# A change to a kernel

A Trainium2 kernel in raw Bass. Each change is traced through the code before it is run; then its result is given, and at the end why.

## The inputs

From the reference program:

~~~python
kernel_name = 'mk_flamingo_gated_d1_seqx_r4_1e1a6c'
~~~

The reference program's inputs, by name, type and shape:

~~~text
x: float32 [8, 256, 512]
ctx_2048: float32 [8, 256, 512]
g_xattn: float32 [1]
g_ffn: float32 [1]
L0_xattn_theta_w: float32 [128, 256]
L0_xattn_theta_b: float32 [128]
L0_xattn_phi_w: float32 [128, 256]
L0_xattn_phi_b: float32 [128]
L0_xattn_g_w: float32 [128, 256]
L0_xattn_g_b: float32 [128]
L0_xattn_ln_gamma: float32 [128, 512]
L0_xattn_ln_beta: float32 [128, 512]
L0_xattn_out_w: float32 [256, 128]
L0_xattn_out_b: float32 [256]
L0_ffn_w1: float32 [2048, 512]
L0_ffn_w2: float32 [2048, 512]
L0_ffn_w3: float32 [512, 2048]
~~~

## The kernel

This version passes the check below. Parts that the changes do not touch are left out, as marked.

~~~python
from contextlib import ExitStack
import concourse.bass as bass
from concourse import mybir
F32 = mybir.dt.float32
BF16 = mybir.dt.bfloat16
F32R = mybir.dt.float32r
ALU = mybir.AluOpType
ACT = mybir.ActivationFunctionType
AX_X = mybir.AxisListType.X
P = 128
ROUND = 1.5 * 2.0 ** 23
LN_EPS = 1e-5
RMS_EPS = 1e-6
QUANT_EPS = 1e-5
QMAX = 127.0
def wait_apart(eng, sem, value, passed):
    eng.wait_ge(sem, value)
    eng.sem_inc(passed, 1)
class Tally:
    def __init__(self, sem):
        self.sem, self.n, self.moved = sem, 0, 0
    def inc(self, ins):
        ins.then_inc(self.sem, 1)
        self.n += 1
    def value(self):
        return self.moved + self.n
    def wait(self, eng):
        eng.wait_ge(self.sem, self.value())
    def enter(self, turns, per_turn):
        self.moved, self.start, self.per_turn = turns * per_turn, self.n, per_turn
    def leave(self, total_turns):
        assert self.n - self.start == self.per_turn, (self.n, self.start, self.per_turn)
        self.moved = 0
        self.n = self.start + self.per_turn * total_turns
def gated_cross_attention_bitffn(nc, x, ctx_in, gates_in, biases_in, theta_wt, phi_wt, g_wt, gamma, beta, out_wt, w1t, w2t, w3t,
                                 out):
    B, D, T = x.shape
    L = theta_wt.shape[1]
    FF = w1t.shape[1]
    DH = D // P
    TC = T // P
    NT = B * DH
    KI = T // P
    KF = FF // P
    FC = FF // 512
    WCOLS = KI * FF
    WCH = WCOLS // 4
    WAB = WCOLS // 8
# ... lines 49 to 54 left out
    with ExitStack() as ctx:
        def sb(name, shape, dt=F32):
            return ctx.enter_context(nc.sbuf_tensor(name, shape, dt))
        def ps(name, shape, dt=F32):
            return ctx.enter_context(nc.psum_tensor(name, shape, dt))
        def sem(name):
            return ctx.enter_context(nc.semaphore(name))
        stage = sb("stage", [P, 2 * WCOLS])
        wq = sb("wq", [P, 3 * WCOLS], BF16)
        x2 = sb("x2", [P, NT * T])
        x_sb = sb("x_sb", [P, 2, DH, T])
# ... lines 66 to 70 left out
        prob = sb("prob", [P, TC, T])
        probT = sb("probT", [P, TC, T])
        hn = sb("hn", [P, T])
        theta_w = sb("theta_w", [P, DH, L])
        phi_w = sb("phi_w", [P, DH, L])
        g_w = sb("g_w", [P, DH, L])
        out_w = sb("out_w", [P, D])
        gam = sb("gam", [P, T])
        bet = sb("bet", [P, T])
        biases = sb("biases", [P, 3 + DH])
        gates = sb("gates", [P, 2])
        tg = sb("tg", [P, 2])
        ident = sb("ident", [P, P])
        identb = sb("identb", [P, P], BF16)
        avg = sb("avg", [P, P])
        rnd = sb("rnd", [P, 1])
        neghalf = sb("neghalf", [P, 2])
        xst = sb("xst", [P, DH, 6])
        xmv = sb("xmv", [P, DH, 2])
        xnm = sb("xnm", [P, DH])
        xve = sb("xve", [P, DH])
        xrs = sb("xrs", [P, DH])
        nmax = sb("nmax", [P, TC])
        esum = sb("esum", [P, TC])
        rsum = sb("rsum", [P, TC])
        tst = sb("tst", [P, 6])
        tmv = sb("tmv", [P, 2])
        tsc = sb("tsc", [P, 8])
        wsum = sb("wsum", [P, 8])
        wpart = sb("wpart", [P, 1])
        wmt = sb("wmt", [P, 1])
# ... lines 102 to 111 left out
        dq = sb("dq", [P, 2])
        S1 = WCOLS
        h_sb = [stage[:, k * FF:(k + 1) * FF] for k in range(2)]
        hT_sb = stage[:, 2 * FF:2 * FF + FF // 2].bitcast(BF16)
        hq = stage[:, 3 * FF:3 * FF + FF // 2].bitcast(BF16)
        y_sb = stage[:, S1:S1 + 2 * T].rearrange("p (k t) -> p k t", k=2)
        xq = stage[:, S1 + 2 * T:S1 + 3 * T].bitcast(BF16)
        xT = stage[:, S1 + 3 * T:S1 + 4 * T].bitcast(BF16)
        sil = stage[:, S1 + 4 * T:S1 + 6 * T].rearrange("p (k t) -> p k t", k=2)
# ... lines 121 to 133 left out
        b_xT = banks[7]
        (consts_loaded, ident_made, gates_ready, xvar_ready, xrstd_ready, xn_ready, xc_made, proj_done, th_ready,
         ph_ready, g_ready, sc_done, smax_ready, exp_done, rsum_ready, pnorm_ready, pT_done, pT_ready,
         tx_done, lmean_ready, mu_done, dev_ready, var_done, txvar_ready, txrstd_ready, gam_done,
         hn_ready, z_ready, out_done, x2_ready, wabs_done, wpart_ready, wtot_done, winv_ready, wround_done,
         wq_done) = [sem(n) for n in (
            "consts_loaded", "ident_made", "gates_ready", "xvar_ready", "xrstd_ready", "xn_ready", "xc_made",
            "proj_done", "th_ready", "ph_ready", "g_ready", "sc_done", "smax_ready", "exp_done", "rsum_ready",
            "pnorm_ready", "pT_done", "pT_ready", "tx_done", "lmean_ready", "mu_done", "dev_ready",
            "var_done", "txvar_ready", "txrstd_ready", "gam_done", "hn_ready", "z_ready", "out_done",
            "x2_ready", "wabs_done", "wpart_ready", "wtot_done", "winv_ready", "wround_done", "wq_done")]
        x_loaded = [sem(f"x_loaded{s}") for s in range(2)]
        c_loaded = [sem(f"c_loaded{s}") for s in range(2)]
        w_loaded = [sem(f"w_loaded{c}") for c in range(4)]
        small_loaded, proj_w_loaded = sem("small_loaded"), sem("proj_w_loaded")
        (fvar_ready, y_ready, frstd_ready, fms_ready, fr_ready, fqs_ready, xq_ready, xt_done, xT_ready, up1_done, up2_done,
         sil_done, hm_done, sq_done, hms_ready, hr_ready, qs_ready, hq_ready, hT_done, hTa_ready,
         hTb_ready, dn_done, xo_ready) = [sem(n) for n in (
            "fvar_ready", "y_ready", "frstd_ready", "fms_ready", "fr_ready", "fqs_ready", "xq_ready", "xt_done", "xT_ready",
            "up1_done", "up2_done", "sil_done", "hm_done", "sq_done", "hms_ready", "hr_ready", "qs_ready",
            "hq_ready", "hT_done", "hTa_ready", "hTb_ready", "dn_done", "xo_ready")]
        xo_free = [sem(f"xo_free{k}") for k in range(2)]
        dve_chain, pool_chain = sem("dve_chain"), sem("pool_chain")
        s12_ready = sem("s12_ready")
        xnm_ready = sem("xnm_ready")
        waits_passed = sem("waits_passed")
        last_hq_ready = sem("last_hq_ready")
        wclip_done = sem("wclip_done")
        thl_ready, phl_ready = sem("thl_ready"), sem("phl_ready")
        NSMALL, NPROJ, NCONST = 2, 3, 3
        block = ctx.enter_context(nc.Block())
        @block.sync
        def _(sp):
            def load_batch(b):
                s = b % 2
                if b >= 2:
                    sp.wait_ge(xc_made, 2 * (b - 1))
                    sp.wait_ge(xn_ready, 2 * (b - 1))
                    sp.wait_ge(proj_done, 3 * (b - 2) + 1)
                sp.dma_start(x_sb[:, s], x_v[b]).then_inc(x_loaded[s], 16)
                sp.dma_start(c_sb[:, s], c_v[b]).then_inc(c_loaded[s], 16)
            def load_weight(k, quarters=range(4)):
                n = w_views[k].shape[1] // 4
                for c in quarters:
                    if k >= 1:
                        sp.wait_ge(w_loaded[c], 16 * k)
                    if k == 2:
                        sp.wait_ge(wq_done, c + 1)
                    dst = stage[:, (k % 2) * WCOLS + c * WCH:(k % 2) * WCOLS + (c + 1) * WCH]
                    sp.dma_start(dst.rearrange("p (k f) -> p k f", k=n), w_views[k][:, n * c:n * (c + 1), :])\
                        .then_inc(w_loaded[c], 16)
            for k in range(2):
                sp.sem_inc(xo_free[k], 16)
            load_batch(0)
            for dst, src in ((gam[:, :], gamma), (bet[:, :], beta), (out_w[:, :], out_wt)):
                sp.dma_start(dst, src).then_inc(consts_loaded, 16)
            load_batch(1)
            load_weight(0)
# ... lines 192 to 200 left out
            def store(t, k):
                sp.wait_ge(xo_ready, t + 1)
                sp.dma_start(out_v[:, bass.ds(t, 1), :], xo[:, k:k + 1, :]).then_inc(xo_free[k], 16)
            with sp.Fori(0, NT // 2) as u:
                store(2 * u, 0)
                store(2 * u + 1, 1)
            for k in range(2):
                sp.wait_ge(xo_free[k], 16 * (NT // 2 + 1))
        @block.gpsimd
        def _(pool):
            link = Tally(pool_chain)
            nc.gpsimd.memset(ident[:, :], 0.0).then_inc(ident_made, 1)
            nc.gpsimd.memset(identb[:, :], 0.0).then_inc(ident_made, 1)
            nc.gpsimd.memset(avg[:, :], 1.0 / P).then_inc(ident_made, 1)
            nc.gpsimd.memset(neghalf[:, :], -0.5).then_inc(ident_made, 1)
            nc.gpsimd.memset(rnd[:, :], ROUND).then_inc(ident_made, 1)
            pool.wait_ge(ident_made, 5)
            for m in (ident, identb):
                nc.gpsimd.affine_select(out=m[:, :], in_=m[:, :], compare_op=ALU.not_equal, fill=1.0, base=0,
                                        pattern=[[-1, P]], channel_multiplier=1).then_inc(ident_made, 1)
            def inv_root(dst, src, ready, n, done):
                pool.wait_ge(ready, n)
                nc.gpsimd.tensor_tensor(dst, src, neghalf[:, 0:src.shape[1]], ALU.pow).then_inc(done, 1)
            def residual(b, s, turn):
                pool.wait_ge(x_loaded[s], 16 * turn)
                pool.wait_ge(c_loaded[s], 16 * turn)
                for o in range(DH):
                    at = x2[:, (2 * b + o) * T:(2 * b + o + 1) * T]
                    nc.gpsimd.tensor_scalar(at, c_sb[:, s, o], biases[:, 3 + o:4 + o], tg[:, 0:1], ALU.add, ALU.mult)\
                        .then_inc(pool_chain, 1)
                    link.n += 1
                    link.wait(pool)
                    nc.gpsimd.tensor_tensor(at, at, x_sb[:, s, o], ALU.add).then_inc(xc_made, 1)
            def weight_round(k, chunks):
                for c in chunks:
                    if c == 0:
                        wait_apart(pool, winv_ready, k + 1, waits_passed)
                    src = stage[:, (k % 2) * WCOLS + c * WCH:(k % 2) * WCOLS + (c + 1) * WCH]
                    nc.gpsimd.tensor_scalar(src, src, winv[:, 0:1], ROUND, ALU.mult, ALU.add).then_inc(wround_done, 1)
            def x_norm(b, s):
                for o in range(DH):
                    nc.gpsimd.tensor_scalar(xn[:, o], x_sb[:, s, o], xnm[:, o:o + 1], xrs[:, o:o + 1],
                                            ALU.add, ALU.mult).then_inc(xn_ready, 1)
            def tx_root(i):
                inv_root(tsc[:, 5:6], tsc[:, 4:5], txvar_ready, i + 1, txrstd_ready)
            def normalise(i, chunks):
                if chunks[0] == 0:
                    wait_apart(pool, rsum_ready, i + 1, waits_passed)
                for c in chunks:
                    nc.gpsimd.tensor_scalar(prob[:, c], prob[:, c], rsum[:, c:c + 1], 1.0, ALU.mult, ALU.mult)\
                        .then_inc(pnorm_ready, 1)
            def step(i, s, turn, before=True, weight=None):
                inv_root(xrs[:, :], xve[:, :], xvar_ready, i + 2, xrstd_ready)
                if weight is not None and s == 1:
                    weight_round(weight, (0, 1))
                pool.wait_ge(xrstd_ready, i + 2)
                wait_apart(pool, proj_done, 3 * i + 3, waits_passed)
                x_norm(i + 1, 1 - s)
                if weight is not None and s == 0:
                    weight_round(weight, (2, 3))
                if before:
                    residual(i + 1, 1 - s, turn + s)
                normalise(i, (0,))
                if before:
                    tx_root(i - 1)
                normalise(i, (1, 2, 3))
                if not before:
                    residual(i + 1, 1 - s, turn + s)
            inv_root(xrs[:, :], xve[:, :], xvar_ready, 1, xrstd_ready)
            pool.wait_ge(xrstd_ready, 1)
            x_norm(0, 0)
            pool.wait_ge(gates_ready, 1)
            residual(0, 0, 1)
            step(0, 0, 1, before=False)
# ... lines 275 to 279 left out
            def prep_quant(u):
                wait_apart(pool, fqs_ready, u + 1, waits_passed)
                for k in range(2):
                    nc.gpsimd.tensor_scalar(y_sb[:, k], y_sb[:, k], fsc[:, 11, k:k + 1], ROUND, ALU.mult, ALU.add)\
                        .then_inc(pool_chain, 1)
                    link.n += 1
                if not (isinstance(u, int) and u == 0):
                    wait_apart(pool, xt_done, u, waits_passed)
                wait_apart(pool, pool_chain, link.value(), waits_passed)
                nc.gpsimd.tensor_scalar(xq, y_sb.rearrange("p k t -> p (k t)"), -ROUND, 1.0, ALU.add, ALU.mult)\
                    .then_inc(xq_ready, 1)
            def root_h(t):
                inv_root(hsc[:, 3:4], hsc[:, 2:3], hms_ready, t + 1, hr_ready)
            def hidden_quant(t, k, last=False):
                if not (isinstance(t, int) and t == 0):
                    wait_apart(pool, hT_done, 2 * t, waits_passed)
                wait_apart(pool, qs_ready, t + 1, waits_passed)
                halves = range(1 if last else 2)
                for half in halves:
                    part = h_sb[k][:, half * FF // 2:(half + 1) * FF // 2]
                    nc.gpsimd.tensor_scalar(part, part, hsc[:, 5:6], ROUND, ALU.mult, ALU.add).then_inc(pool_chain, 1)
                    link.n += 1
                for half in halves:
                    wait_apart(pool, pool_chain, link.value() - (len(halves) - 1 - half), waits_passed)
                    nc.gpsimd.tensor_scalar(hq[:, half * FF // 2:(half + 1) * FF // 2],
                                            h_sb[k][:, half * FF // 2:(half + 1) * FF // 2], -ROUND, 1.0,
                                            ALU.add, ALU.mult).then_inc(hq_ready, 1)
            def pair(u, last=False):
                if not last:
                    prep_root(u + 1)
                    if isinstance(u, int) and u == 0:
                        tx_root(B - 1)
                    prep_root_square(u + 1)
                root_h(2 * u)
                hidden_quant(2 * u, 0)
                if not last:
                    prep_quant(u + 1)
                root_h(2 * u + 1)
                hidden_quant(2 * u + 1, 1, last)
            def prep_root(u):
                inv_root(fsc[:, 1], fsc[:, 0], fvar_ready, 2 * u + 2, frstd_ready)
            def prep_root_square(u):
                inv_root(fsc[:, 3], fsc[:, 2], fms_ready, u + 1, fr_ready)
            prep_root(0)
            prep_root_square(0)
            weight_round(B // 2 - 2, (0,))
            prep_quant(0)
            weight_round(B // 2 - 2, (1,))
            tx_root(B - 2)
            normalise(B - 1, range(TC))
            weight_round(B // 2 - 2, (2, 3))
            for c in (2, 3):
                dst = wq[:, 2 * WCOLS + c * WCH:2 * WCOLS + (c + 1) * WCH]
                wait_apart(pool, wround_done, 4 * 2 + c + 1, waits_passed)
                nc.gpsimd.tensor_scalar(dst, stage[:, c * WCH:(c + 1) * WCH], -ROUND, 1.0, ALU.add, ALU.min)\
                    .then_inc(wclip_done, 1)
                wait_apart(pool, wclip_done, 2 * (c - 2) + 1, waits_passed)
                nc.gpsimd.tensor_scalar(dst, dst, 1.0, -1.0, ALU.mult, ALU.max).then_inc(wclip_done, 1)
            pair(0)
            with pool.Fori(1, NT // 2 - 1) as u:
                link.enter(u - 1, 6)
                pair(u)
                link.leave(NT // 2 - 2)
            pair(NT // 2 - 1, last=True)
        @block.scalar
        def _(act):
            for dst, src in ((theta_w, theta_wt), (phi_w, phi_wt), (g_w, g_wt)):
                act.dma_start(dst[:, :, :], src.rearrange("(h p) l -> p h l", p=P)).then_inc(proj_w_loaded, 16)
            act.dma_start(biases[:, :], biases_in).then_inc(small_loaded, 16)
            act.dma_start(gates[:, :], gates_in.rearrange("(a n) -> a n", a=1).to_broadcast([P, 2]))\
                .then_inc(small_loaded, 16)
            act.wait_ge(small_loaded, 16 * NSMALL)
            nc.scalar.activation(tg[:, :], gates[:, :], ACT.Tanh).then_inc(gates_ready, 1)
            def weight_abs(k, c):
                if c % 2 == 0:
                    act.wait_ge(w_loaded[c // 2], 16 * (k + 1))
                if c == 0:
                    if not (isinstance(k, int) and k == 0):
                        wait_apart(act, wpart_ready, k, waits_passed)
                src = stage[:, bass.ds((k % 2) * WCOLS + c * WAB, WAB)]
                nc.scalar.activation(wq[:, bass.ds(k * WCOLS + c * WAB, WAB)], src, ACT.Abs,
                                     accum_out=wsum[:, c:c + 1]).then_inc(wabs_done, 1)
            def center(u, k):
                wait_apart(act, fvar_ready, 2 * u + 2, waits_passed)
                if not (isinstance(u, int) and u == 0):
                    wait_apart(act, xq_ready, u, waits_passed)
                nc.scalar.activation(y_sb[:, k], x2[:, bass.ds((2 * u + k) * T, T)], ACT.Identity,
                                     bias=fsc[:, 12, k:k + 1]).then_inc(y_ready, 1)
            def evac_x(u, bank=b_xT):
                act.wait_ge(xt_done, u + 1)
                nc.scalar.copy(xT, bank[:, :].bitcast(BF16)).then_inc(xT_ready, 1)
            def relu(i):
                act.wait_ge(hn_ready, i + 1)
                nc.scalar.activation(hn[:, :], hn[:, :], ACT.Relu).then_inc(z_ready, 1)
            def evac_p(i, chunks):
                for c in chunks:
                    act.wait_ge(pT_done, 4 * i + c + 1)
                    nc.scalar.copy(probT[:, c], b_pt[c % 2][:, :]).then_inc(pT_ready, 1)
            def i_is_last(i):
                return isinstance(i, int) and i == B - 1
            def step(i, s, before=True, older=True, weight=None):
                half = 4 * (1 - s)
                def piece(n):
                    if weight is not None:
                        weight_abs(weight, half + n)
                act.wait_ge(proj_done, 3 * i + 1)
                nc.scalar.activation(th[:, 0], b_th[:, :], ACT.Identity, bias=biases[:, 0:1]).then_inc(th_ready, 1)
                piece(0)
                act.wait_ge(proj_done, 3 * i + 2)
                nc.scalar.activation(ph[:, 0], b_ph[:, :], ACT.Identity, bias=biases[:, 1:2]).then_inc(ph_ready, 1)
                if older:
                    relu(i - 2)
                if not older:
                    piece(1)
                act.wait_ge(proj_done, 3 * i + 3)
                nc.scalar.copy(gs[:, s], b_gt[:, :]).then_inc(g_ready, 1)
                if older:
                    piece(1)
                if i_is_last(i):
                    center(0, 0)
                    center(0, 1)
                if before:
                    evac_p(i - 1, (0, 1))
                piece(2)
                if before:
                    evac_p(i - 1, (2, 3))
                if i_is_last(i):
                    evac_x(0, banks[5])
                piece(3)
                for c in range(TC):
                    if c == 0 and not (isinstance(i, int) and i == 0):
                        act.wait_ge(rsum_ready, i)
                    act.wait_ge(smax_ready, 4 * i + c + 1)
                    nc.scalar.activation(prob[:, c], b_sc[c][:, :], ACT.Exp, bias=nmax[:, c:c + 1],
                                         accum_out=esum[:, c:c + 1]).then_inc(exp_done, 1)
# ... lines 415 to 421 left out
            def silu(t, k, c, u):
                if c == 0 and k == 0:
                    act.wait_ge(s12_ready, 2 * u + 2)
                act.wait_ge(up1_done, 4 * t + c + 1)
                bank = b_first[c][0] if isinstance(t, int) and t == 0 else b_u1[c % 2]
                nc.scalar.activation(sil[:, c % 2], bank[:, :], ACT.Silu, scale=s12[:, 0, k:k + 1])\
                    .then_inc(sil_done, 1)
            def square(t, k, c):
                act.wait_ge(hm_done, 4 * t + c + 1)
                if c == 0 and not (isinstance(t, int) and t == 0):
                    act.wait_ge(hms_ready, t)
                if c > 0:
                    act.wait_ge(sq_done, 4 * t + c)
                nc.scalar.activation(junk, h_sb[k][:, c * 512:(c + 1) * 512], ACT.Square,
                                     accum_out=ssq[:, c:c + 1]).then_inc(sq_done, 1)
            def evac_h(t):
                for half, ready in enumerate((hTa_ready, hTb_ready)):
                    act.wait_ge(hT_done, 2 * t + 1 + half)
                    nc.scalar.copy(hT_sb[:, half * FF // 2:(half + 1) * FF // 2], b_hT[half][:, :].bitcast(BF16))\
                        .then_inc(ready, 1)
            def tile(t, k, u, before=True, prep=True, first=0):
                if first == 0:
                    silu(t, k, 0, u)
                silu(t, k, 1, u)
                square(t, k, 0)
                silu(t, k, 2, u)
                square(t, k, 1)
                if before:
                    evac_h(t - 1)
                silu(t, k, 3, u)
                square(t, k, 2)
                square(t, k, 3)
                if k == 0 and prep:
                    center(u + 1, 0)
                    center(u + 1, 1)
                if k == 1 and prep:
                    evac_x(u + 1)
            silu(0, 0, 0, 0)
            relu(B - 2)
            silu(0, 0, 1, 0)
            square(0, 0, 0)
            evac_p(B - 1, (0, 1))
            square(0, 0, 1)
            evac_p(B - 1, (2, 3))
            silu(0, 0, 2, 0)
            square(0, 0, 2)
            silu(0, 0, 3, 0)
            relu(B - 1)
            square(0, 0, 3)
            silu(1, 1, 0, 0)
            center(1, 0)
            center(1, 1)
            tile(1, 1, 0, first=1)
            with act.Fori(1, NT // 2 - 1) as u:
                tile(2 * u, 0, u)
                tile(2 * u + 1, 1, u)
            tile(NT - 2, 0, NT // 2 - 1, prep=False)
            tile(NT - 1, 1, NT // 2 - 1, prep=False)
            evac_h(NT - 1)
        @block.vector
        def _(dve):
            link = Tally(dve_chain)
            V = nc.vector
            def x_stats(b, s, turn):
                dve.wait_ge(x_loaded[s], 16 * turn)
                for o in range(DH):
                    link.inc(V.bn_stats(xst[:, o], x_sb[:, s, o]))
            def x_mean(b):
                wait_apart(dve, dve_chain, link.value(), waits_passed)
                for o in range(DH):
                    link.inc(V.bn_aggr(xmv[:, o], xst[:, o]))
                link.wait(dve)
                if not (isinstance(b, int) and b == 0):
                    dve.wait_ge(xn_ready, 2 * b)
                V.tensor_scalar(xnm[:, :], xmv[:, :, 0], -1.0, None, ALU.mult).then_inc(xnm_ready, 1)
                V.tensor_scalar(xve[:, :], xmv[:, :, 1], LN_EPS, None, ALU.add).then_inc(xvar_ready, 1)
            def row_max(i, c):
                dve.wait_ge(sc_done, 4 * i + c + 1)
                V.tensor_reduce(nmax[:, c:c + 1], b_sc[c][:, :], AX_X, ALU.max, negate=True)\
                    .then_inc(smax_ready, 1)
            def weight_scale(k):
                dve.wait_ge(wtot_done, k + 1)
                link.inc(V.tensor_scalar(wmt[:, :], b_st[:, 4:5], 1.0 / WCOLS, QUANT_EPS, ALU.mult, ALU.max))
                link.wait(dve)
                V.tensor_copy(wmean[:, bass.ds(k, 1)], wmt[:, :])
                V.reciprocal(winv[:, :], wmt[:, :]).then_inc(winv_ready, 1)
            def weight_clip(k, c):
                dve.wait_ge(wround_done, 4 * k + c + 1)
                dst = wq[:, bass.ds(k * WCOLS + c * WCH, WCH)]
                src = stage[:, bass.ds((k % 2) * WCOLS + c * WCH, WCH)]
                link.inc(V.tensor_scalar(dst, src, ROUND, 1.0, ALU.subtract, ALU.min))
                link.wait(dve)
                V.tensor_scalar(dst, dst, -1.0, None, ALU.max).then_inc(wq_done, 1)
            def low_part(i, dst, bank, column, high_ready, low_ready):
                dve.wait_ge(high_ready, i + 1)
                V.scalar_tensor_tensor(dst[:, 1], bank[:, :], biases[:, column:column + 1], dst[:, 0],
                                       ALU.add, ALU.subtract).then_inc(low_ready, 1)
            def low_parts(i):
                low_part(i, th, b_th, 0, th_ready, thl_ready)
                low_part(i, ph, b_ph, 1, ph_ready, phl_ready)
            def weight_part(k):
                dve.wait_ge(wabs_done, 8 * k + 8)
                V.tensor_reduce(wpart[:, :], wsum[:, :], AX_X, ALU.add).then_inc(wpart_ready, 1)
            def tx_var(i):
                dve.wait_ge(var_done, i + 1)
                V.tensor_scalar(tsc[:, 4:5], b_st[:, 1:2], LN_EPS, None, ALU.add).then_inc(txvar_ready, 1)
            def tx_norm(i):
                dve.wait_ge(txrstd_ready, i + 1)
                dve.wait_ge(gam_done, i + 1)
                V.scalar_tensor_tensor(hn[:, :], hn[:, :], tsc[:, 5:6], bet[:, :], ALU.mult, ALU.add)\
                    .then_inc(hn_ready, 1)
            def add_out(i):
                for o in range(DH):
                    dve.wait_ge(out_done, 2 * i + o + 1)
                    dve.wait_ge(xc_made, 2 * i + o + 1)
                    at = x2[:, bass.ds((2 * i + o) * T, T)]
                    V.scalar_tensor_tensor(at, b_at[o][:, :], tg[:, 0:1], at, ALU.mult, ALU.add).then_inc(x2_ready, 1)
            def tx_mean(i):
                dve.wait_ge(tx_done, i + 1)
                link.inc(V.bn_stats(tst[:, :], b_gt[:, :]))
                wait_apart(dve, dve_chain, link.value(), waits_passed)
                link.inc(V.bn_aggr(tmv[:, :], tst[:, :]))
                link.wait(dve)
                V.tensor_tensor(tsc[:, 0:1], tmv[:, 0:1], biases[:, 2:3], ALU.add).then_inc(lmean_ready, 1)
            def tx_dev(i):
                dve.wait_ge(mu_done, i + 1)
                link.inc(V.tensor_tensor(tsc[:, 1:2], biases[:, 2:3], b_st[:, 0:1], ALU.subtract))
                link.wait(dve)
                link.inc(V.tensor_tensor(tsc[:, 2:3], tmv[:, 0:1], tsc[:, 1:2], ALU.add))
                link.wait(dve)
                V.scalar_tensor_tensor(tsc[:, 3:4], tsc[:, 2:3], tsc[:, 2:3], tmv[:, 1:2], ALU.mult, ALU.add)\
                    .then_inc(dev_ready, 1)
            def tx_gamma(i):
                if not (isinstance(i, int) and i == 0):
                    dve.wait_ge(out_done, 2 * i)
                V.scalar_tensor_tensor(hn[:, :], b_gt[:, :], tsc[:, 1:2], gam[:, :], ALU.add, ALU.mult)\
                    .then_inc(gam_done, 1)
            def sum_inverse(i):
                dve.wait_ge(exp_done, 4 * i + 4)
                V.reciprocal(rsum[:, :], esum[:, :]).then_inc(rsum_ready, 1)
            def step(i, s, turn, before=True, older=True, weight=None):
                if weight is not None and s == 1:
                    weight_part(weight)
                if s == 0 or not older:
                    x_stats(i + 1, 1 - s, turn + s)
                if older:
                    tx_norm(i - 2)
                if s == 1 and older:
                    x_stats(i + 1, 1 - s, turn + s)
                x_mean(i + 1)
                low_parts(i)
                if weight is not None and s == 0:
                    weight_clip(weight, 1)
                if weight is not None and s == 1:
                    weight_scale(weight)
                if older:
                    add_out(i - 2)
                if weight is not None:
                    weight_clip(weight, (2, 0)[s])
                if before:
                    tx_mean(i - 1)
                row_max(i, 0)
                if before:
                    tx_dev(i - 1)
                row_max(i, 1)
                row_max(i, 2)
                row_max(i, 3)
                if before:
                    tx_var(i - 1)
                    tx_gamma(i - 1)
                sum_inverse(i)
                if weight is not None and s == 0:
                    weight_clip(weight, 3)
# ... lines 595 to 601 left out
            PER = 4 * 2 + 4 * 2 + 1 + 4
# ... lines 603 to 607 left out
            def fix_factors():
                dve.wait_ge(winv_ready, 3)
                link.inc(V.tensor_scalar(fk[:, :], wmean[:, :], 1.0 / QMAX, None, ALU.mult))
                link.wait(dve)
                link.inc(V.tensor_scalar(fk[:, 2:3], fk[:, 2:3], tg[:, 1:2], None, ALU.mult))
                link.wait(dve)
            def x2_tile(t):
                return x2[:, bass.ds(t * T, T)]
            def row_stats(u, k):
                link.inc(V.bn_stats(fst[:, k], x2_tile(2 * u + k)))
            def prep_mean(u):
                wait_apart(dve, dve_chain, link.value(), waits_passed)
                for k in range(2):
                    link.inc(V.bn_aggr(fmv[:, k], fst[:, k]))
                link.wait(dve)
                V.tensor_scalar(fsc[:, 12], fmv[:, :, 0], -1.0, None, ALU.mult).then_inc(fvar_ready, 1)
                V.tensor_scalar(fsc[:, 0], fmv[:, :, 1], LN_EPS, None, ALU.add).then_inc(fvar_ready, 1)
            def prep_square(u):
                dve.wait_ge(frstd_ready, u + 1)
                link.inc(V.tensor_tensor(fsc[:, 4], fmv[:, :, 1], fsc[:, 1], ALU.mult))
                link.wait(dve)
                link.inc(V.tensor_tensor(fsc[:, 5], fsc[:, 4], fsc[:, 1], ALU.mult))
                link.wait(dve)
                V.tensor_scalar(fsc[:, 2], fsc[:, 5], RMS_EPS, None, ALU.add).then_inc(fms_ready, 1)
            def prep_max(u, k):
                dve.wait_ge(y_ready, 2 * u + 1 + k)
                link.inc(V.tensor_reduce(fsc[:, 6, k:k + 1], y_sb[:, k], AX_X, ALU.max, apply_absolute_value=True))
            def prep_scale(u, n):
                if n == 0:
                    dve.wait_ge(fr_ready, u + 1)
                else:
                    link.wait(dve)
                if n == 0:
                    link.inc(V.tensor_tensor(fsc[:, 7], fsc[:, 1], fsc[:, 3], ALU.mult))
                elif n == 1:
                    link.inc(V.tensor_tensor(fsc[:, 8], fsc[:, 6], fsc[:, 7], ALU.mult))
                elif n == 2:
                    link.inc(V.tensor_scalar(fsc[:, 9], fsc[:, 8], QUANT_EPS, None, ALU.max))
                elif n == 3:
                    link.inc(V.reciprocal(fsc[:, 10], fsc[:, 9]))
                else:
                    V.scalar_tensor_tensor(fsc[:, 11], fsc[:, 10], QMAX, fsc[:, 7], ALU.mult, ALU.mult)\
                        .then_inc(fqs_ready, 1)
            def set_scales(u):
                V.tensor_scalar(s12[:, 0], fsc[:, 9], fk[:, 0:1], None, ALU.mult).then_inc(s12_ready, 1)
                V.tensor_scalar(s12[:, 1], fsc[:, 9], fk[:, 1:2], None, ALU.mult).then_inc(s12_ready, 1)
                dve.wait_ge(s12_ready, 2 * u + 2)
            def hmul(t, k, c):
                dve.wait_ge(up2_done, 4 * t + c + 1)
                dve.wait_ge(sil_done, 4 * t + c + 1)
                if c == 0 and not (isinstance(t, int) and t < 2):
                    dve.wait_ge(hq_ready, 2 * (t - 1))
                bank = b_first[c][1] if isinstance(t, int) and t == 0 else b_u2[c % 2]
                V.scalar_tensor_tensor(h_sb[k][:, c * 512:(c + 1) * 512], bank[:, :], s12[:, 1, k:k + 1],
                                       sil[:, c % 2], ALU.mult, ALU.mult).then_inc(hm_done, 1)
            def absmax(t, k, c):
                dve.wait_ge(hm_done, 4 * t + c + 1)
                link.inc(V.tensor_reduce(m4[:, c:c + 1], h_sb[k][:, c * 512:(c + 1) * 512], AX_X, ALU.max,
                                         apply_absolute_value=True))
            def mean_square(t):
                dve.wait_ge(sq_done, 4 * t + 4)
                link.inc(V.tensor_reduce(hsc[:, 1:2], ssq[:, :], AX_X, ALU.add))
                link.wait(dve)
                V.tensor_scalar(hsc[:, 2:3], hsc[:, 1:2], 1.0 / FF, RMS_EPS, ALU.mult, ALU.add).then_inc(hms_ready, 1)
            def hidden_scale(t, k):
                link.wait(dve)
                link.inc(V.tensor_reduce(hsc[:, 0:1], m4[:, :], AX_X, ALU.max))
                mean_square(t)
                dve.wait_ge(hr_ready, t + 1)
                link.inc(V.tensor_scalar(hsc[:, 4:5], hsc[:, 0:1], hsc[:, 3:4], QUANT_EPS, ALU.mult, ALU.max))
                link.wait(dve)
                link.inc(V.reciprocal(hsc[:, 6:7], hsc[:, 4:5]))
                link.wait(dve)
                V.scalar_tensor_tensor(hsc[:, 5:6], hsc[:, 6:7], QMAX, hsc[:, 3:4], ALU.mult, ALU.mult)\
                    .then_inc(qs_ready, 1)
                link.inc(V.tensor_scalar(dq[:, k:k + 1], hsc[:, 4:5], fk[:, 2:3], None, ALU.mult))
                link.wait(dve)
            def down(t, k, u):
                dve.wait_ge(dn_done, t + 1)
                dve.wait_ge(xo_free[k], 16 * (u + 1))
                V.scalar_tensor_tensor(xo[:, k], b_dn[:, :], dq[:, k:k + 1], x2_tile(t), ALU.mult, ALU.add)\
                    .then_inc(xo_ready, 1)
            def tile(t, k, u, down_before=True, prep=True, first=0):
                even, odd = k == 0 and prep, k == 1 and prep
                if first == 0:
                    hmul(t, k, 0)
                if odd:
                    prep_max(u + 1, 1)
                if even:
                    row_stats(u + 1, 0)
                hmul(t, k, 1)
                if even:
                    row_stats(u + 1, 1)
                if odd:
                    prep_scale(u + 1, 1)
                absmax(t, k, 0)
                if odd:
                    prep_scale(u + 1, 2)
                    prep_scale(u + 1, 3)
                hmul(t, k, 2)
                if odd:
                    prep_scale(u + 1, 4)
                if even:
                    prep_mean(u + 1)
                if down_before:
                    down(t - 2, k, u - 1)
                absmax(t, k, 1)
                hmul(t, k, 3)
                if even:
                    prep_square(u + 1)
                absmax(t, k, 2)
                absmax(t, k, 3)
                hidden_scale(t, k)
                if odd:
                    set_scales(u + 1)
                if even:
                    prep_scale(u + 1, 0)
                    prep_max(u + 1, 0)
            weight_part(B // 2 - 2)
            tx_norm(B - 3)
            row_stats(0, 0)
            row_stats(0, 1)
            prep_mean(0)
            low_parts(B - 1)
            prep_square(0)
            weight_scale(B // 2 - 2)
            add_out(B - 3)
            fix_factors()
            prep_max(0, 0)
            prep_max(0, 1)
            for n in range(5):
                prep_scale(0, n)
            set_scales(0)
            tx_mean(B - 2)
# ... lines 742 to 747 left out
            tx_gamma(B - 2)
            sum_inverse(B - 1)
            tx_norm(B - 2)
            weight_clip(B // 2 - 2, 0)
            hmul(0, 0, 0)
            hmul(0, 0, 1)
            absmax(0, 0, 0)
            absmax(0, 0, 1)
            add_out(B - 2)
            weight_clip(B // 2 - 2, 1)
            row_stats(1, 0)
            row_stats(1, 1)
            prep_mean(1)
            tx_mean(B - 1)
            tx_dev(B - 1)
            hmul(0, 0, 2)
            tx_gamma(B - 1)
            tx_var(B - 1)
            absmax(0, 0, 2)
            tx_norm(B - 1)
            hmul(0, 0, 3)
            absmax(0, 0, 3)
            add_out(B - 1)
            hmul(1, 1, 0)
            prep_square(1)
            hidden_scale(0, 0)
            prep_scale(1, 0)
            prep_max(1, 0)
            tile(1, 1, 0, down_before=False, first=1)
            FPER = 2 * (4 + 5) + 4 + 2 + 2 + 4
            with dve.Fori(1, NT // 2 - 1) as u:
                link.enter(u - 1, FPER)
                tile(2 * u, 0, u)
                tile(2 * u + 1, 1, u)
                link.leave(NT // 2 - 2)
            tile(NT - 2, 0, NT // 2 - 1, prep=False)
            tile(NT - 1, 1, NT // 2 - 1, prep=False)
            last_half = h_sb[1][:, FF // 2:]
            link.inc(V.tensor_scalar(last_half, last_half, hsc[:, 5:6], ROUND, ALU.mult, ALU.add))
            link.wait(dve)
            dve.wait_ge(hT_done, 2 * NT - 2)
            V.tensor_scalar(hq[:, FF // 2:], last_half, -ROUND, 1.0, ALU.add, ALU.mult).then_inc(last_hq_ready, 1)
            down(NT - 2, 0, NT // 2 - 1)
            down(NT - 1, 1, NT // 2 - 1)
        @block.tensor
        def _(pe):
            mm, tr = nc.tensor.matmul, nc.tensor.transpose
            def static_zero(i):
                return isinstance(i, int) and i == 0
# ... lines 797 to 820 left out
            def out_proj(i, halves, last=False):
                if static_zero(i) and halves[0] == 0:
                    pe.wait_ge(consts_loaded, 16 * NCONST)
                if last and halves[0] == 0:
                    pe.wait_ge(x2_ready, 2 * i)
                elif isinstance(i, int) and i == B - 2 and halves[0] == 0:
                    pe.wait_ge(hm_done, 2)
                elif halves[0] == 0:
                    pe.wait_ge(exp_done, 4 * i + 8)
                pe.wait_ge(z_ready, i + 1)
                for o in halves:
                    mm(b_at[o][:, :], out_w[:, o * P:(o + 1) * P], hn[:, :], start=True, stop=True).then_inc(out_done, 1)
            def values(i, s, out_half=None, last=False):
                if static_zero(i):
                    pe.wait_ge(ident_made, 7)
                pe.wait_ge(pnorm_ready, 4 * i + 4)
                def contract(c):
                    pe.wait_ge(pT_ready, 4 * i + c + 1)
                    if c == 0 and not last:
                        pe.wait_ge(g_ready, i + 2)
                    return mm(b_gt[:, :], gs[:, s, c * P:(c + 1) * P], probT[:, c], start=c == 0, stop=c == TC - 1)
# ... lines 842 to 852 left out
            def mean_mm(i):
                pe.wait_ge(lmean_ready, i + 1)
                if not static_zero(i):
                    pe.wait_ge(txvar_ready, i)
                mm(b_st[:, 0:1], avg[:, :], tsc[:, 0:1], start=True, stop=True).then_inc(mu_done, 1)
            def var_mm(i):
                pe.wait_ge(dev_ready, i + 1)
                mm(b_st[:, 1:2], avg[:, :], tsc[:, 3:4], start=True, stop=True).then_inc(var_done, 1)
            def turn_x(u, bank=b_xT):
                pe.wait_ge(xq_ready, u + 1)
                if static_zero(u):
                    pe.wait_ge(pT_ready, 4 * (B - 2) + 3)
                for n in range(2 * KI):
                    last = tr(bank[:, :].bitcast(BF16)[:, n * P:(n + 1) * P], xq[:, n * P:(n + 1) * P], identb[:, :])
                last.then_inc(xt_done, 1)
            def step(i, s, turn, before=True, older=True, weight=None):
                project(i, s, turn)
                if weight is not None and s == 1:
                    pe.wait_ge(wpart_ready, weight + 1)
                    pe.wait_ge(txvar_ready, i - 1)
                    mm(b_st[:, 4:5], avg[:, :], wpart[:, :], start=True, stop=True).then_inc(wtot_done, 1)
                if before:
                    values(i - 1, 1 - s, out_proj if older else None)
                for c in range(TC):
                    if c == 2 and isinstance(i, int) and i == B - 1:
                        turn_x(0, b_pt[0])
                    if c == 0:
                        pe.wait_ge(thl_ready, i + 1)
                        pe.wait_ge(phl_ready, i + 1)
                    if c >= 2 and older:
                        pe.wait_ge(x2_ready, 2 * i + c - 5)
                    elif c >= 2 and before:
                        pe.wait_ge(exp_done, 4 * i + c - 3)
                    for n, (a, b) in enumerate(((0, 0), (0, 1), (1, 0))):
                        last = mm(b_sc[c][:, :], th[:, a, c * P:(c + 1) * P], ph[:, b], start=n == 0, stop=n == 2)
                    last.then_inc(sc_done, 1)
                    if c == 1 and before:
                        if weight is not None and s == 1:
                            pe.wait_ge(winv_ready, weight + 1)
                        mean_mm(i - 1)
                if before:
                    var_mm(i - 1)
# ... lines 895 to 901 left out
            def up(t, k, c):
                first = static_zero(t)
                if first and c == 0:
                    pe.wait_ge(exp_done, 4 * B - 2)
                    pe.wait_ge(xT_ready, 1)
                    pe.wait_ge(wq_done, 8)
                elif first and c == 1:
                    pe.wait_ge(exp_done, 4 * B)
# ... lines 910 to 921 left out
                for w, (bank, done) in enumerate(zip(pair, (up1_done, up2_done))):
                    for q in range(KI):
                        at = w * WCOLS + q * FF + c * 512
                        last = mm(bank[:, :], xT[:, (k * KI + q) * P:(k * KI + q + 1) * P], wq[:, at:at + 512],
                                  start=q == 0, stop=q == KI - 1)
                    last.then_inc(done, 1)
            def turn_h(t):
                for half in range(2):
                    if isinstance(t, int) and t == NT - 1 and half == 1:
                        pe.wait_ge(last_hq_ready, 1)
                    else:
                        pe.wait_ge(hq_ready, 2 * t + half + 1)
                    if not static_zero(t):
                        pe.wait_ge((hTa_ready, hTb_ready)[half], t)
                    for n in range(KF // 2):
                        at = (half * KF // 2 + n) * P
                        last = tr(b_hT[half][:, :].bitcast(BF16)[:, n * P:(n + 1) * P], hq[:, at:at + P], identb[:, :])
                    last.then_inc(hT_done, 1)
            def down(t, turn=None):
                if not static_zero(t):
                    pe.wait_ge(xo_ready, t)
                else:
                    pe.wait_ge(wq_done, 10)
                    pe.wait_ge(wclip_done, 4)
                for q in range(KF):
                    if q == KF // 2 and turn is not None:
                        turn_x(turn)
                    if q % (KF // 2) == 0:
                        pe.wait_ge((hTa_ready, hTb_ready)[q // (KF // 2)], t + 1)
                    at = 2 * WCOLS + q * T
                    last = mm(b_dn[:, :], hT_sb[:, q * P:(q + 1) * P], wq[:, at:at + T], start=q == 0, stop=q == KF - 1)
                last.then_inc(dn_done, 1)
            def tile(t, k, u, before=True, prep=True, first=0):
                if k == 0:
                    pe.wait_ge(xT_ready, u + 1)
                for c in range(first, FC):
                    if c == 3 and before:
                        turn_h(t - 1)
                    up(t, k, c)
                if before:
                    down(t - 1, u + 1 if k == 1 and prep else None)
# ... lines 963 to 980 left out
def kernel(**inputs):
# ... lines 982 to 999 left out
    args = [nc.dram_tensor(f"{name}_dram", a.shape, mybir.dt.from_np(a.dtype), kind="ExternalInput").ap()
            for name, a in arrays.items()]
    out = nc.dram_tensor("out_dram", arrays["x"].shape, F32, kind="ExternalOutput").ap()
# ... lines 1003 to 1006 left out
~~~

## The check

Each version is built for the chip and then run in the instruction-level simulator with its race detector on. The run must end, and the outputs must be finite and agree with the reference within bounds. A version can fail by a data race, a semaphore race, a deadlock, NaN or inf, wrong values, a read of memory that it has not written, or a refusal by the build. The simulator fills memory that was never written with NaN and refuses most reads of bytes that still belong to an earlier tile.

## Change 1, to the kernel above

~~~diff
--- before.py
+++ after.py
@@ -83,7 +83,7 @@
         ident = sb("ident", [P, P])
         identb = sb("identb", [P, P], BF16)
         avg = sb("avg", [P, P])
-        rnd = sb("rnd", [P, 1])
+        neground = sb("neground", [P, 1])
         neghalf = sb("neghalf", [P, 2])
         xst = sb("xst", [P, DH, 6])
         xmv = sb("xmv", [P, DH, 2])
@@ -158,7 +158,7 @@
         xnm_ready = sem("xnm_ready")
         waits_passed = sem("waits_passed")
         last_hq_ready = sem("last_hq_ready")
-        wclip_done = sem("wclip_done")
+        wsub_done = sem("wsub_done")
         thl_ready, phl_ready = sem("thl_ready"), sem("phl_ready")
         NSMALL, NPROJ, NCONST = 2, 3, 3
         block = ctx.enter_context(nc.Block())
@@ -213,7 +213,7 @@
             nc.gpsimd.memset(identb[:, :], 0.0).then_inc(ident_made, 1)
             nc.gpsimd.memset(avg[:, :], 1.0 / P).then_inc(ident_made, 1)
             nc.gpsimd.memset(neghalf[:, :], -0.5).then_inc(ident_made, 1)
-            nc.gpsimd.memset(rnd[:, :], ROUND).then_inc(ident_made, 1)
+            nc.gpsimd.memset(neground[:, :], -ROUND).then_inc(ident_made, 1)
             pool.wait_ge(ident_made, 5)
             for m in (ident, identb):
                 nc.gpsimd.affine_select(out=m[:, :], in_=m[:, :], compare_op=ALU.not_equal, fill=1.0, base=0,
@@ -328,13 +328,6 @@
             tx_root(B - 2)
             normalise(B - 1, range(TC))
             weight_round(B // 2 - 2, (2, 3))
-            for c in (2, 3):
-                dst = wq[:, 2 * WCOLS + c * WCH:2 * WCOLS + (c + 1) * WCH]
-                wait_apart(pool, wround_done, 4 * 2 + c + 1, waits_passed)
-                nc.gpsimd.tensor_scalar(dst, stage[:, c * WCH:(c + 1) * WCH], -ROUND, 1.0, ALU.add, ALU.min)\
-                    .then_inc(wclip_done, 1)
-                wait_apart(pool, wclip_done, 2 * (c - 2) + 1, waits_passed)
-                nc.gpsimd.tensor_scalar(dst, dst, 1.0, -1.0, ALU.mult, ALU.max).then_inc(wclip_done, 1)
             pair(0)
             with pool.Fori(1, NT // 2 - 1) as u:
                 link.enter(u - 1, 6)
@@ -368,6 +361,11 @@
             def evac_x(u, bank=b_xT):
                 act.wait_ge(xt_done, u + 1)
                 nc.scalar.copy(xT, bank[:, :].bitcast(BF16)).then_inc(xT_ready, 1)
+            def weight_sub(k, c):
+                act.wait_ge(wround_done, 4 * k + c + 1)
+                src = stage[:, (k % 2) * WCOLS + c * WCH:(k % 2) * WCOLS + (c + 1) * WCH]
+                nc.scalar.activation(wq[:, k * WCOLS + c * WCH:k * WCOLS + (c + 1) * WCH], src, ACT.Identity,
+                                     bias=neground[:, 0:1]).then_inc(wsub_done, 1)
             def relu(i):
                 act.wait_ge(hn_ready, i + 1)
                 nc.scalar.activation(hn[:, :], hn[:, :], ACT.Relu).then_inc(z_ready, 1)
@@ -461,8 +459,10 @@
             silu(0, 0, 1, 0)
             square(0, 0, 0)
             evac_p(B - 1, (0, 1))
+            weight_sub(B // 2 - 2, 2)
+            evac_p(B - 1, (2, 3))
             square(0, 0, 1)
-            evac_p(B - 1, (2, 3))
+            weight_sub(B // 2 - 2, 3)
             silu(0, 0, 2, 0)
             square(0, 0, 2)
             silu(0, 0, 3, 0)
@@ -559,6 +559,10 @@
             def sum_inverse(i):
                 dve.wait_ge(exp_done, 4 * i + 4)
                 V.reciprocal(rsum[:, :], esum[:, :]).then_inc(rsum_ready, 1)
+            def weight_clip_only(k, c, n):
+                dve.wait_ge(wsub_done, n)
+                dst = wq[:, k * WCOLS + c * WCH:k * WCOLS + (c + 1) * WCH]
+                V.tensor_scalar(dst, dst, 1.0, -1.0, ALU.min, ALU.max).then_inc(wq_done, 1)
             def step(i, s, turn, before=True, older=True, weight=None):
                 if weight is not None and s == 1:
                     weight_part(weight)
@@ -760,6 +764,7 @@
             prep_mean(1)
             tx_mean(B - 1)
             tx_dev(B - 1)
+            weight_clip_only(B // 2 - 2, 2, 1)
             hmul(0, 0, 2)
             tx_gamma(B - 1)
             tx_var(B - 1)
@@ -767,10 +772,11 @@
             tx_norm(B - 1)
             hmul(0, 0, 3)
             absmax(0, 0, 3)
+            weight_clip_only(B // 2 - 2, 3, 2)
             add_out(B - 1)
+            hidden_scale(0, 0)
             hmul(1, 1, 0)
             prep_square(1)
-            hidden_scale(0, 0)
             prep_scale(1, 0)
             prep_max(1, 0)
             tile(1, 1, 0, down_before=False, first=1)
@@ -941,8 +947,7 @@
                 if not static_zero(t):
                     pe.wait_ge(xo_ready, t)
                 else:
-                    pe.wait_ge(wq_done, 10)
-                    pe.wait_ge(wclip_done, 4)
+                    pe.wait_ge(wq_done, 12)
                 for q in range(KF):
                     if q == KF // 2 and turn is not None:
                         turn_x(turn)
~~~

### Trace

1. The hunks, in order.
 - `rnd` [P,1] becomes `neground` [P,1], and its Pool memset now writes -ROUND.
 - Semaphore `wclip_done` becomes `wsub_done`.
 - The Pool loop for c = 2, 3 is removed. It read `stage` chunks 2 and 3, wrote `wq` chunks 2 and 3 of weight 2, waited on `wround_done` 11 and 12 and on `wclip_done` 1 and 3, and gave four `wclip_done` increments.
 - ACT gains `weight_sub`: it waits `wround_done`, reads `stage` and `neground`, writes `wq`, increments `wsub_done`.
 - The ACT tail gains two `weight_sub` calls, and `evac_p(B - 1, (2, 3))` moves ahead of `square(0, 0, 1)`.
 - DVE gains `weight_clip_only`: in place on `wq`, waits `wsub_done`, increments `wq_done`. It is called twice, before `hmul(0, 0, 2)` and after `absmax(0, 0, 3)`.
 - `hidden_scale(0, 0)` on DVE moves from after `prep_square(1)` to before `hmul(1, 1, 0)`.
 - PE `down(0)` waits `wq_done` 12 in place of `wq_done` 10 and `wclip_done` 4.

2. Sizes. The removed line `4 * 2 + c + 1` stands for weight k = 2, and k is `B // 2 - 2`, so B = 8. The reshapes use KI = T/P, with WCOLS = KI*FF and WCH = WCOLS/4. If KI = 4 (TC is iterated as four chunks), WCH = FF. Weight 2 sits in `stage[:, 0:WCOLS]`: chunk 0 is `h_sb[0]`, chunk 1 is `h_sb[1]`, chunk 2 contains `hT_sb`, chunk 3 contains `hq`.

3. Is `neground` written before ACT reads it? Pool writes it and then does `pool.wait_ge(ident_made, 5)`. The `wround_done` increments come later on Pool, and ACT waits `wround_done` 11 before the read. The bias is a [128,1] pointer operand, which ScalarE accepts. An fp32 input with bf16 output into SBUF is also ordinary. Ordered.

4. Is `wq` for weight 2 safe for ACT to overwrite? Its earlier writer is `weight_abs` with ACT.Abs, on ACT too. The chain `wabs_done` → `wpart_ready` → `wtot_done` → `winv_ready` → `wround_done` runs between the two, since `weight_part` waits `8 * k + 8`. This closes on completion, not merely on issue order.

5. `weight_clip_only(2, 2, 1)` waits `wsub_done` 1 and the second call waits 2. ACT issues c = 2 and then c = 3, so 1 stands for chunk 2 and 2 for chunk 3. Count of `wq_done`: 4 for weight 0, 4 for weight 1, 2 for the `weight_clip` calls of weight 2, and 2 new ones, which makes 12. `down(0)` waits exactly 12.

6. Can Pool overwrite `stage` chunk 3 (`hq`) while ACT still reads it? Formerly Pool itself read that chunk before `hidden_quant(0, 0)`. Now `hidden_quant` for t = 0 waits only `qs_ready` 1, beyond its own chain. `qs_ready` comes from `hidden_scale(0, 0)`, which on DVE now follows `weight_clip_only(..., 3, 2)` and therefore its wait on `wsub_done` 2. ACT's read is complete by then. For chunk 2, `hT_sb` is written by `evac_h(0)`, which waits `hT_done`, which follows `hq_ready`, so the same chain covers it.

7. ACT order in the tail: `evac_p(B-1, (0,1))`, `weight_sub` chunk 2, `evac_p (2,3)`, `square(0,0,1)`, `weight_sub` chunk 3. The wait for `wround_done` 11 needs Pool to pass `prep_quant(0)`, `tx_root(B - 2)` and `normalise(B - 1, ...)`. These need `fqs_ready` 1, `txvar_ready` 7 and `rsum_ready` 8. DVE gives the first from `prep_scale(0, 4)` and the last from `sum_inverse(B - 1)`, both before the first `hmul`. The `tx_var(B - 2)` call lies in lines left out. PE's `values` is partly left out, so the exact bank waits of the moved `evac_p` are not settled here.

8. Now the moved `hidden_scale(0, 0)`. What does it wait for?
 - `link.wait`, its own engine's chain, already issued.
 - In `mean_square`, `sq_done` 4, from ACT `square(0, 0, 3)`. ACT reaches that after `relu(B - 1)`, which needs `hn_ready` 8 from `tx_norm(B - 1)`, earlier on DVE.
 - `dve.wait_ge(hr_ready, t + 1)`, that is `hr_ready` 1.
 `hr_ready` is incremented only by Pool's `root_h`: `inv_root(hsc[:, 3:4], hsc[:, 2:3], hms_ready, t + 1, hr_ready)`. The first one is `root_h(0)` in `pair(0)`.

9. What must Pool pass before `root_h(0)`? `pair(0)` with u = 0 and last False runs in this order:
 - `prep_root(1)`: waits `fvar_ready` 4. `prep_mean(0)` and `prep_mean(1)` give two each, both earlier on DVE. Passes.
 - `tx_root(B - 1)`: waits `txvar_ready` 8, from `tx_var(B - 1)`, earlier on DVE. Passes.
 - `prep_root_square(1)`: `inv_root(fsc[:, 3], fsc[:, 2], fms_ready, u + 1, fr_ready)`, so `fms_ready` 2.
 - only then `root_h(0)`.

10. Who brings `fms_ready` to 2? The one increment is in `prep_square`: `V.tensor_scalar(fsc[:, 2], ...).then_inc(fms_ready, 1)`. `prep_square(0)` gives 1. The next call is `prep_square(1)`. Could it lie in the left-out tail lines? No: it is printed below, and its inputs come from `prep_mean(1)`, also printed after that gap. Before the change the order was `hmul(1, 1, 0)`, `prep_square(1)`, `hidden_scale(0, 0)`. After the change it is `hidden_scale(0, 0)`, `hmul(1, 1, 0)`, `prep_square(1)`.

11. Putting the two streams together: DVE stands in `hidden_scale(0, 0)` at `hr_ready >= 1`, with `prep_square(1)` behind it. Pool stands in `prep_root_square(1)` at `fms_ready >= 2` with the value 1, with `root_h(0)` behind it. `pool.wait_ge` is a blocking wait in Pool's stream, and the DVE wait is equally blocking in its own. The Trainium skill gives each engine its own instruction stream with synchronisation by semaphores only, and calls the VectorE and GpSimd queues strict FIFO, so neither later instruction can pass its wait. No third engine increments either semaphore. The cycle is closed and independent of timing.

12. Do the remaining places fail sooner? `link.n` bookkeeping is unaffected by the move, since these calls are outside the Fori. The clip is a legal single-source DVE op over SBUF. Nothing in steps 3 to 6 showed an unordered access before the point of the stall.

13. Weighing: the weight path is consistent in counts and orders, and placing `hidden_scale` after the chunk 3 clip does protect `hq`. The cost of that placement is the cycle of step 11, certain on every schedule, before any output tile is stored. The forecast is that the run stalls with DVE on `hr_ready` and Pool on `fms_ready`.

Verdict before the run: it deadlocks (chance of passing: 3 in 100).

### Result

The version deadlocked.

~~~text
DeadlockException: Deadlock detected!
simulate(): machine quiescent with 46 timeline(s) still parked — deadlock:
  core 0 I-1707: parked on SemWait { wait: SyncWait { sync_type: semaphore, id: 161, ant_name: Some("hr_ready"), wait_mode: sem_ge_imm, wait_value: Some(1), wait_reg: None }, receive_overhead_ns: 7 }
  core 0 I-2668: parked on SemWait { wait: SyncWait { sync_type: semaphore, id: 158, ant_name: Some("hm_done"), wait_mode: sem_ge_imm, wait_value: Some(5), wait_reg: None }, receive_overhead_ns: 29 }
[cut]
~~~

## Trying a fix

Step 11 found this cycle: the message's `hr_ready` >= 1 is DVE in `hidden_scale(0, 0)`; Pool's `fms_ready` wait is not in the cut excerpt. `hm_done` >= 5 needs the stalled `hmul(1, 1, 0)`. Placing `prep_square(1)` first supplies `fms_ready` 2 and keeps the moved scale before that `hmul`.

~~~diff
--- before.py
+++ after.py
@@ -775,7 +775,7 @@
             weight_clip_only(B // 2 - 2, 3, 2)
             add_out(B - 1)
+            prep_square(1)
             hidden_scale(0, 0)
             hmul(1, 1, 0)
-            prep_square(1)
             prep_scale(1, 0)
             prep_max(1, 0)
~~~

`prep_square(1)` needs only `frstd_ready` 2, which Pool gives in `prep_root(1)` before its `fms_ready` wait. Pool then reaches `root_h(0)`, so `hr_ready` becomes 1 and DVE goes on to `hmul(1, 1, 0)`. The chunk 3 clip still precedes `qs_ready`, and no count changes. The risk is a race hidden behind the stall, perhaps through left-out PE bank waits; the printed orders show none. Chance of passing: 88 in 100.

The patched version passed the check.

The run confirms that the swap cures the cycle with the rest of change 1 in place; it was not run on a chip. It adds no wait. The forecast's "needs only `frstd_ready` 2" holds for other engines' counts; `prep_square` also waits twice on DVE's own chain.

## Why change 1 failed

The deciding rule comes from the code's waits and order, with the Trainium skill's big picture page: each engine has its own instruction stream, and the streams synchronise only through semaphores. Before the change, `prep_square(1)` stood ahead of `hidden_scale(0, 0)`, and that protected it. A chip would hang too, since the skill's page on debugging hangs lists unsatisfiable semaphore waits as a cause (not run).

The trace in hindsight. Steps 8 to 11 decided it. The numbers recount: `fvar_ready` 4, `txvar_ready` 8, `fms_ready` 2, `sq_done` 4, `wq_done` 12. Step 7 left the moved `evac_p(B - 1, (2, 3))` open because `values` is partly left out. The repair does not touch that move and the patched version passed, so that order completes in the simulator. The count in step 5 takes four `wq_done` increments each for weights 0 and 1, whose calls are partly left out; the waits for 8 and formerly 10 agree with it.

To carry over. When a call that waits for another engine is moved earlier in a stream, list every wait the other engine must pass before the awaited increment. Check that none of them is fed, directly or through a further engine, by an instruction now behind the moved call.
